# A change to a kernel

A Trainium2 kernel in raw Bass. Each change is traced through the code before it is run; then its result is given, and at the end why.

## The inputs

The reference program's inputs, by name, type and shape:

~~~text
L0_attn_a_x: float32 [2, 512, 256]
L0_attn_a_block_values: float32 [128, 64, 64, 16]
L0_attn_a_cols: int32 [128]
L0_attn_a_rows: int32 [128]
L0_attn_b_Wq: float32 [2048, 256]
L0_attn_b_Wk: float32 [512, 256]
L0_attn_b_Wv: float32 [512, 256]
L0_attn_b_Wo: float32 [256, 2048]
L0_attn_b_q_scale: float32 [128]
L0_attn_b_k_scale: float32 [128]
L0_ffn_gate_w: float32 [16, 256]
L0_ffn_w13: float32 [16, 352, 256]
L0_ffn_w2: float32 [16, 256, 176]
L0_ffn_sw13: float32 [704, 256]
L0_ffn_sw2: float32 [256, 352]
~~~

## The kernel

This version passes the check below. Parts that the changes do not touch are left out, as marked.

~~~python
from contextlib import ExitStack
import concourse.bass as bass
from concourse import mybir
F32 = mybir.dt.float32
F32R = mybir.dt.float32r
BF16 = mybir.dt.bfloat16
I32 = mybir.dt.int32
ALU = mybir.AluOpType
ACT = mybir.ActivationFunctionType
AX_X = mybir.AxisListType.X
P = 128
B, C, D = 2, 512, 256
NT = B * C // P
GC = C // P
KH = D // P
NBLK, BS, KS = 128, 64, 16
NCB = C // BS
NST = KS // 2
XPITCH = 272
M = D // 2
# ... lines 21 to 23 left out
NPE, ND = 5, 3
OB, DB, RING = 8, 8, 6
# ... lines 26 to 29 left out
NSH = len(SHARED)
NTILE = NSH + NRT
HALF = B * C // 2
HT = NT // 2
# ... lines 34 to 38 left out
TOFF = [P * sum(NQ - i for i in range(k)) for k in range(NQ + 1)]
# ... lines 40 to 47 left out
def layernorm_factors(tag, cm, pm, order, parts):
    stats, moments, var_eps, rstd, X, xn = (pm[n] for n in ("stats", "moments", "var_eps", "rstd", "X", "xn"))
    s = {n: cm(f"{tag}_{n}") for n in ("stats_done", "moments_done", "var_ready", "rstd_ready", "xn_ready")}
# ... lines 51 to 55 left out
    def through(part):
        return sum(len(positions(i)) for i in range(part + 1))
    def variances(v, part):
        cols = parts[part]
# ... lines 60 to 63 left out
        v.tensor_scalar(var_eps[:, cols], moments[:, cols, 1], LN_EPS, None, ALU.add).then_inc(s["var_ready"], 1)
    def powers(g, part):
        cols = parts[part]
        g.wait_ge(s["var_ready"], part + 1)
        g.tensor_tensor(rstd[:, cols], var_eps[:, cols], pm["minus_half"][:, cols], ALU.pow)\
         .then_inc(s["rstd_ready"], 1)
    def normalize(v, part):
        v.wait_ge(s["rstd_ready"], part + 1)
        for n in positions(part):
            v.tensor_scalar(xn[:, n, :], X[:, order[n], :], moments[:, n, 0:1], rstd[:, n:n + 1],
                            ALU.subtract, ALU.mult).then_inc(s["xn_ready"], 1)
    return dict(statistics=statistics, variances=variances, powers=powers, normalize=normalize,
                xn_ready=s["xn_ready"], order=order, last=len(parts) - 1,
                ready_order=[n for part in range(len(parts)) for n in positions(part)])
def layernorm_engines(tag, factors, banks, fillers, added, ctx, nc, cm, pm, ps):
    sb = lambda n, s, d: ctx.enter_context(nc.sbuf_tensor(f"{tag}_{n}", s, d))
# ... lines 80 to 82 left out
    def low_half(v, half, parts=range(KH)):
        for kh in parts:
            b = half * KH + kh
            v.wait_ge(s["xt_hi_done"], b + 1)
            dst = slice(half * HALF, half * HALF + HALF)
            v.tensor_tensor(xt_lo[:, kh, dst], banks[b][:], xt_hi[:, kh, dst].bitcast(F32),
                            ALU.subtract).then_inc(s["xt_lo_done"], 1)
    def tensor(t, half):
        if half == 1:
            added(t)
        for done in range(HT * half, HT * half + HT):
            n = factors["ready_order"][done]
            cols = slice((n - HT * half) * P, (n - HT * half + 1) * P)
            t.wait_ge(factors["xn_ready"], done + 1)
            for kh in range(KH):
                m = t.transpose(banks[half * KH + kh][:, cols], xn[:, n, kh * P:(kh + 1) * P], pm["ident"][:])
                if done == HT * half + HT - 1:
# ... lines 100 to 102 left out
    def scalar(a, halves=range(2)):
        for b in range(halves[0] * KH, halves[-1] * KH + KH):
            half, kh = divmod(b, KH)
            a.wait_ge(s["xt_ready"], b + 1)
            a.activation(xt_hi[:, kh, half * HALF:half * HALF + HALF], banks[b][:], ACT.Copy)\
# ... lines 108 to 110 left out
def first_ffn_weights(tag, cm, pm, prefetched):
    hi, lo, raw = pm["first_hi"][:], pm["first_lo"][:], pm["first_w"][:, 0:FIRST_W2]
    hi_done, lo_done = cm(f"{tag}_w13_hi_done"), cm(f"{tag}_w13_lo_done")
    def round_high(a):
        prefetched(a)
        a.activation(hi, raw, ACT.Copy).then_inc(hi_done, 1)
    def low(g):
        g.wait_ge(hi_done, 1)
        g.tensor_tensor(lo, raw, hi.bitcast(F32), ALU.subtract).then_inc(lo_done, 1)
    return dict(round=round_high, low=low, hi=hi, lo=lo, hi_done=hi_done, lo_done=lo_done)
def conv_phase(nc, cm, pm, ps, ins, following, prefetch, first_weights):
    with ExitStack() as ctx:
        sb = lambda n, s, d: ctx.enter_context(nc.sbuf_tensor(f"cv_{n}", s, d))
        NW = NCB * NCB
        CHUNK = OB * P
        DROW = ND * BS
        NDC = NBLK // DB
        shared = sb("shared", [P, 3 * DB * DROW], F32)
        raw_d = [shared[:, i * DB * DROW:(i + 1) * DB * DROW].rearrange("p (n f) -> p n f", n=DB) for i in (2, 0, 1)]
        X0, XA, XB, X1 = range(4)
        LG = GC // 2
        xs = [shared[:, b * DB * DROW:b * DB * DROW + LG * 4 * M].rearrange("p (n s m) -> p n s m", n=LG, s=4) for b in range(B)]
        xh = [shared[:, b * DB * DROW + LG * 4 * M:(b + 1) * DB * DROW].rearrange("p (n t) -> p n t", n=LG) for b in range(B)]
        xc_hi, xc_lo = (sb(f"xc_{part}", [P, NCB // 2, B, 3, SPITCH], F32R) for part in ("hi", "lo"))
        xp = sb("xp", [P, NCB // 2, B, XPITCH], F32)
# ... lines 136 to 141 left out
        NLOW = NW // 4
        ws_hi, ws_lo = ([pm["held"][:, (2 * i + part) * NLOW * BS:(2 * i + part + 1) * NLOW * BS]
                         .rearrange("p (w o) -> p w o", w=NLOW) for i in range(2)] for part in range(2))
        ws_hi += [sb("ws_hi2", [P, NLOW, BS], F32R)[:]]
        ws_lo += [sb("ws_lo2", [P, NLOW, BS], F32R)[:]]
# ... lines 147 to 153 stand in the diff
        line = sb("line", [1, 2, NBLK], I32)
        line_f = sb("line_f", [1, 2, NBLK], F32)
        line_sum, line_high = sb("line_sum", [1, NBLK], F32), sb("line_high", [1, 2, NBLK], F32)
        line_pair = sb("line_pair", [1, NBLK], I32)
        pair = sb("pair", [P, 1], F32)
        high = sb("high", [P, 1], F32)
        pair_iota, pair_iota_f = sb("pair_iota", [P, NW], I32), sb("pair_iota_f", [P, NW], F32)
        onehot = sb("onehot", [P, NW], F32)
        ones = pm["ones"]
        spare = pm["spare"]
        zeros = pm["zeros"]
        any_high = sb("any_high", [1, 1], I32)
        stats, moments = sb("stats", [P, NT, 6], F32), sb("moments", [P, NT, 2], F32)
        var_eps, rstd = sb("var_eps", [P, NT], F32), sb("rstd", [P, NT], F32)
        s = {n: cm(f"cv_{n}") for n in (
# ... lines 169 to 175 stand in the diff
        raw_d_in = [cm(f"cv_raw_d_in{i}") for i in range(3)]
        X = pm["X"]
        EARLY, WARM = 11, 16
        BANKS = 3
        P2_BANK = 3
        SB = BS // OB
        FIR = NST
        ADDED_ORDER = ((5, 0), (7, 0), (FIR + 2, 0), (5, 1), (FIR + 2, 1), (7, 1), (FIR + 3, 0), (6, 0), (FIR + 3, 1), (6, 1))
        LAST_PRODUCTS = ((5, 0), (FIR + 2, 0), (FIR + 2, 1), (FIR + 3, 0), (FIR + 3, 1), (6, 0), (7, 0), (5, 1), (6, 1), (7, 1))
        LAST_OF = ((FIR + 3, 1), (7, 0), (7, 1))
# ... lines 186 to 208 stand in the diff
                    sp.wait_ge(s["summed"], c - RING + 1)
                sp.dma_start(raw[c % RING], ins["wconv"][c]).then_inc(raw_in[c % RING], 16)
            def input_half(b):
                part = slice(b * GC, (b + 1) * GC)
                sp.dma_start(X[:, part, :].rearrange("p n t -> p (n t)"),
                             ins["x_tiles"][:, b * GC * D:(b + 1) * GC * D]).then_inc(x_in[b], 16)
            sp.dma_start(colrow[:, 0:1], ins["cols"].rearrange("(n a) -> n a", a=1)).then_inc(s["cr_in"], 16)
# ... lines 216 to 218 left out
            sp.dma_start(line[:, 0, :], ins["cols"].rearrange("(a n) -> a n", a=1)).then_inc(s["line_in"], 16)
# ... lines 220 to 225 left out
            for c in range(6, NPE * SB):
                bank_blocks(c)
            prefetch[0](sp)
        def scalar(a):
            def round_input(i):
                if i == 0:
                    a.wait_ge(s["pads_ready"], 3)
                a.wait_ge(s["x_parts"], 3 * (i // 4 + 1))
                dst, src = copies(i)
                a.activation(dst(xc_hi), src, ACT.Copy).then_inc(s["xc_hi_done"], 1)
            def round_banks(st, banks=range(SB)):
# ... lines 237 to 254 stand in the diff
                if SLOT[f] in (0, 2):
                    a.wait_ge(s["ws_free"], NPE + 2)
                a.activation(row_part(ws_hi[SLOT[f]], r), row_part(low_of(f), r), ACT.Copy).then_inc(s["ws_hi_done"], 1)
            a.wait_ge(s["fill_ready"], 2)
            a.activation(spare[:], ones[:], ACT.Copy)
            round_banks(0, range(0, 5))
            for i in range(3):
                round_banks(0, range(5 + i, 6 + i))
                round_input(i)
# ... lines 264 to 275 stand in the diff
            for f, r in ADDED_ORDER:
                round_sums(f, r)
            first_weights["round"](a)
            a.activation(spare[:], ones[:], ACT.Silu)
        def gpsimd(g):
            g.iota(pair_iota[:], pattern=[[NW // 2, 2], [NCB // 2, 2], [NCB, NCB // 2], [1, NCB // 2]], base=0,
# ... lines 282 to 286 left out
            for x in (xc_hi, xc_lo):
                g.memset(x[:].rearrange("p c b s m -> p (c b s) m")[:, :, 0:FT - 1].bitcast(F32), 0.0).then_inc(s["pads_ready"], 1)
            g.memset(xp[:].rearrange("p c b t -> p (c b) t")[:, :, 0:KS - 1], 0.0).then_inc(s["pads_ready"], 1)
# ... lines 290 to 295 left out
            def clear_sums(parts):
                for q in parts:
                    g.memset(acc[:, :, q * NW // ZEROED:(q + 1) * NW // ZEROED, :], 0.0).then_inc(s["acc_zeroed"], 1)
            def powers(b):
                part = slice(b * GC, (b + 1) * GC)
                g.wait_ge(s["var_ready"], b + 1)
                g.tensor_tensor(rstd[:, part], var_eps[:, part], pm["minus_half"][:, part], ALU.pow)\
                 .then_inc(s["rstd_ready"], 1)
            def differences(b):
                x = xs[b]
                g.wait_ge(s["xn_ready"], GC * b + LG)
# ... lines 307 to 338 stand in the diff
            clear_sums(range(0, 3))
            powers(0)
            g.wait_ge(s["pads_ready"], 3)
            differences(0)
            powers(1)
            differences(1)
            clear_sums(range(3, ZEROED))
# ... lines 346 to 373 stand in the diff
                    added_pair_sums(i, r)
            first_weights["low"](g)
            following["powers"](g, 0)
            following["powers"](g, 1)
        def rows_of(r):
            return X[:].rearrange("p (b g) (m h) -> p g h b m", b=B, h=2)[:, r]
        def add_phases(v, r, closed, done, batch=slice(0, B)):
            v.wait_ge(s["conv_done"], closed)
            dst = rows_of(r)[:, :, batch, :]
            v.tensor_tensor(dst, dst, ps[4 + r][:].rearrange("p (h b m) -> p h b m", h=2, b=B)[:, :, batch, :], ALU.add)\
             .then_inc(s["x_added"], 1)
            v.wait_ge(s["x_added"], done)
        def add_common(v, r, closed, done):
            v.wait_ge(s["conv_done"], closed)
            dst = rows_of(r)
            both = ps[P2_BANK][:, r * D:(r + 1) * D].rearrange("p (b m) -> p b m", b=B).unsqueeze(1).to_broadcast([P, 2, B, M])
            v.tensor_tensor(dst, dst, both, ALU.add).then_inc(s["x_added"], 1)
            v.wait_ge(s["x_added"], done)
        def row_statistics(v, r, batches=range(B)):
            following["statistics"](v, [following["order"].index(b * GC + r) for b in batches])
        def last_rows(v, low_half):
            low_half(v, 0)
            for b in range(B):
                add_phases(v, 1, GC + 1, 6 + b, slice(b, b + 1))
# ... lines 398 to 401 left out
        def vector(v):
# ... lines 403 to 409 left out
            v.scalar_tensor_tensor(out=pair[:], in0=colrow_f[:, 0:1], scalar=float(NCB), in1=colrow_f[:, 1:2],
                                   op0=ALU.mult, op1=ALU.add).then_inc(s["pair_part"], 1)
            v.tensor_tensor(high[:], colrow_f[:, 0:1], colrow_f[:, 1:2], ALU.max).then_inc(s["pair_part"], 1)
            v.wait_ge(s["pair_part"], 2)
            v.tensor_scalar(onehot[:], pair_iota_f[:], pair[:, 0:1], None, ALU.is_equal).then_inc(s["onehot_ready"], 1)
            v.tensor_scalar(high[:], high[:], float(NCB // 2), None, ALU.is_ge).then_inc(s["pair_ready"], 1)
# ... lines 416 to 430 stand in the diff
                return nc.values_load_multi_w_load_instructions(
                    line_pair[0:1, d * DB:(d + 1) * DB], engines=[mybir.EngineType.DVE], min_val=0, max_val=NW - 1,
                    skip_runtime_bounds_check_because="columns and rows are numbers of channel blocks, 0 to 7 each")[1]
            def add_block(i, pairs):
                d, n = divmod(i, DB)
                if n == 0:
                    v.wait_ge(raw_d_in[d % 3], 16 * (d // 3 + 1))
                for k in range(2):
                    part = slice(k * BS // 2, (k + 1) * BS // 2)
                    dst = acc[:, :, bass.ds(pairs[n], 1), part].rearrange("p e a f -> p e (a f)")
                    src = raw_d[d % 3][:, n, :].rearrange("p (e f) -> p e f", e=ND)[:, :, part]
                    add = v.tensor_tensor(dst, dst, src, ALU.add)
                    add._wait_ge(s["added"], i * 2 + k + 1)
                    add.then_inc(s["added"], 1)
            def statistics(b):
                v.wait_ge(x_in[b], 16)
                for n in range(b * GC, (b + 1) * GC):
                    v.bn_stats(stats[:, n, :], X[:, n, :]).then_inc(s["stats_done"], 1)
            def variances(b):
                for n in range(b * GC, (b + 1) * GC):
                    v.wait_ge(s["stats_done"], n + 1)
                    v.bn_aggr(moments[:, n, :], stats[:, n, :]).then_inc(s["moments_done"], 1)
                v.wait_ge(s["moments_done"], (b + 1) * GC)
                part = slice(b * GC, (b + 1) * GC)
                v.tensor_scalar(var_eps[:, part], moments[:, part, 1], LN_EPS, None, ALU.add)                 .then_inc(s["var_ready"], 1)
            def normalize(b):
                v.wait_ge(s["rstd_ready"], b + 1)
                for n in range(b * GC, (b + 1) * GC):
                    g = n - b * GC
                    if g < LG:
                        dst, src = xs[b][:, g, X0::X1, :], X[:, n, :].rearrange("p (m h) -> p h m", h=2)
                    else:
                        dst, src = xh[b][:, g - LG, :], X[:, n, :]
                    v.tensor_scalar(dst, src, moments[:, n, 0:1], rstd[:, n:n + 1],
                                    ALU.subtract, ALU.mult).then_inc(s["xn_ready"], 1)
            def split_input(i):
                dst, src = copies(i)
                v.wait_ge(s["xc_hi_done"], i + 1)
                v.tensor_tensor(dst(xc_lo), src, dst(xc_hi).bitcast(F32), ALU.subtract).then_inc(s["xc_lo_done"], 1)
            low_banks(0, range(0, 2))
# ... lines 471 to 474 left out
            low_banks(0, range(2, 3))
            v.wait_ge(s["cr_conv"], 3)
            v.scalar_tensor_tensor(out=line_sum[:], in0=line_f[:, 0, :], scalar=float(NCB // 2), in1=line_f[:, 1, :],
                                   op0=ALU.mult, op1=ALU.add).then_inc(s["cr_conv"], 1)
            for n, step in enumerate((NW // 4, NLOW - NCB // 2)):
                v.tensor_scalar(line_high[:, n, :], line_f[:, n, :], float(NCB // 2), float(step), ALU.is_ge, ALU.mult)\
                 .then_inc(s["cr_conv"], 1)
            low_banks(0, range(3, 4))
            v.wait_ge(s["cr_conv"], 6)
            v.tensor_tensor(line_sum[:], line_sum[:], line_high[:, 0, :], ALU.add).then_inc(s["cr_conv"], 1)
            normalize(0)
            v.wait_ge(s["cr_conv"], 7)
            v.tensor_tensor(line_pair[:], line_sum[:], line_high[:, 1, :], ALU.add).then_inc(s["cr_conv"], 1)
            low_banks(0, range(4, 5))
            statistics(1)
            variances(1)
            low_banks(0, range(5, 6))
            normalize(1)
            for i in range(2):
                low_banks(0, range(6 + i, 7 + i))
                split_input(i)
            for i in range(2, 8):
                low_banks(1, range(i - 2, i - 1))
                split_input(i)
            low_banks(1, range(6, 7))
            v.sem_inc(s["added"], 2)
            v.wait_ge(s["cr_conv"], 8)
            pairs = load_pairs(0)
            v.wait_ge(s["acc_zeroed"], ZEROED)
# ... lines 504 to 522 stand in the diff
                add_phases(v, r, n + 1, n + 1)
                row_statistics(v, r)
            following["variances"](v, 0)
            for r in range(LG):
                add_common(v, r, 3, 3 + r)
            following["normalize"](v, 0)
# ... lines 529 to 532 left out
        def tensor(t):
            t.wait_ge(s["fill_ready"], 1)
            def open_accumulators(steps):
                for n in steps:
                    t.matmul(ps[P2_BANK + n % (GC + 1)][:], zeros[:, 0:P], zeros[:], start=n <= GC, stop=False)
            open_accumulators(range(EARLY))
            t.wait_ge(s["pair_ready"], 1)
            t.wait_ge(s["fill_ready"], 2)
            t.matmul(ps[0][0:1, 0:1], high[:, 0:1], ones[:, 0:1], start=True, stop=True).then_inc(s["count_ready"], 1)
            open_accumulators(range(EARLY, WARM))
            t.sem_inc(s["ws_free"], 2)
            def sum_bank(st, q):
# ... lines 545 to 551 stand in the diff
                m.then_inc(s["summed"], 1)
            def products(f, c, r):
                w = pair_index(c, 2 * r)
                if f >= FIR:
                    stream, tap, bank = X0, 2 * (f - FIR), ps[P2_BANK][:, r * D:(r + 1) * D]
# ... lines 557 to 559 left out
                hi, lo = (x[:, c, :, stream, tap:tap + M] for x in (xc_hi, xc_lo))
                w_hi, w_lo = (x[SLOT[f]][:, w:w + 2, :].rearrange("p c o -> p (c o)") for x in (ws_hi, ws_lo))
                last = c == NCB // 2 - 1 and (f, r) in LAST_OF
                for n, (lhs, rhs) in enumerate(((w_hi, hi), (w_lo, hi), (w_hi, lo))):
                    m = t.matmul(bank, lhs, rhs, start=False, stop=last and n == 2)
                if last:
                    m.then_inc(s["conv_done"], 1)
            def high_products(st):
                tap = 2 * (st // 2)
                for c in range(NCB):
                    for r in range(GC):
# ... lines 571 to 577 stand in the diff
                            t.matmul(ps[4 + r][:], sums, row, start=False, stop=False)
                            continue
                        for x in (xc_hi, xc_lo):
                            common, part = (x[:, c, :, stream, tap:tap + M].bitcast(F32) for stream in (X0, (XA, XB)[h]))
# ... lines 582 to 591 stand in the diff
                t.matmul(ps[4 + r][:, 0:1], zeros[:, 0:P], zeros[:, 0:1], start=False, stop=True)\
# ... lines 593 to 604 stand in the diff
                        following["turn"](t)
                    for c in range(NCB // 2):
                        products(f, c, r)
            def sum_and_convolve(st, woven):
                done = 0
# ... lines 610 to 619 stand in the diff
            def paced(f):
                return [units(f, slice(lo, hi)) for lo, hi in ((0, 0), (0, 0), (0, 2), (2, 2), (2, 4), (4, 4), (4, 6), (6, 8))]
            t.wait_ge(s["onehot_ready"], 1)
            t.wait_ge(s["flag_ready"], 1)
            flag = t.value_load(any_high[0:1, 0:1], min_val=0, max_val=1)
            for st in range(2):
                for q in range(SB):
# ... lines 627 to 633 stand in the diff
            sum_and_convolve(2, paced(1))
            finish_products(1)
            first = [units(FIR, slice(4 * i, 4 * i + 4)) for i in range(2)] + [[]] * (SB - 2)
            sum_and_convolve(3, [a + b for a, b in zip(first, paced(2))])
            finish_products(2)
# ... lines 639 to 645 stand in the diff
            convolve_added()
    def ended(e):
        e.wait_ge(s["conv_done"], GC + 1)
    def added(t):
        t.wait_ge(s["x_added"], 7)
    return dict(finish=last_rows, added=added, turned=True), ended, (sync, scalar, gpsimd, vector, tensor)
def attention_weights(cm, pm):
# ... lines 653 to 658 left out
        both = raw[:].rearrange("p (k f) -> p k f", k=KH)
        return both[:, :, 0:REP * HD], both[:, :, REP * HD:(REP + 2) * HD]
    def round_kv(a, raw):
        a.activation(kv_hi, views(raw)[1], ACT.Copy).then_inc(s["wkv_hi_done"], 1)
    def round_q(a, raw):
        a.activation(q_hi, views(raw)[0], ACT.Copy).then_inc(s["wq_hi_done"], 1)
    def low_kv(p, raw, g):
        p.wait_ge(s["wkv_hi_done"], g + 1)
        p.tensor_tensor(kv_lo, views(raw)[1], kv_hi.bitcast(F32), ALU.subtract).then_inc(s["wkv_lo_done"], 1)
    def low_q(p, raw, g):
        p.wait_ge(s["wq_hi_done"], g + 1)
        p.tensor_tensor(q_lo, views(raw)[0], q_hi.bitcast(F32), ALU.subtract).then_inc(s["wq_lo_done"], 1)
    return dict(parts=(q_hi, q_lo, kv_hi, kv_lo), s=s, round_kv=round_kv, round_q=round_q, low_kv=low_kv, low_q=low_q)
def ffn_phase(nc, cm, pm, ps, ins, tag, factors, turn_banks, unfinished, prefetched, following, qkv, first_weights, ended, closing, out):
    with ExitStack() as ctx:
        sb = lambda n, s, d: ctx.enter_context(nc.sbuf_tensor(f"{tag}_{n}", s, d))
        xt_hi, xt_lo, xt_hi_done, xt_done, ln = layernorm_engines(tag, factors, [ps[i] for i in turn_banks], 0 if unfinished["turned"] else 2, unfinished["added"],
# ... lines 676 to 696 left out
        logit_rows = slice(SHARED[0], SHARED[0] + NE)
# ... lines 698 to 708 left out
        X = pm["X"]
        pg, pu, py = ps[0:4:2], ps[1:4:2], ps[4:8]
# ... lines 711 to 713 left out
        def in_set(x, k):
            blocks = x.rearrange("p (a b c) -> p a b c", a=2, b=2)
            return blocks[:, :, k] if closing[0] == (0, 2) else blocks[:, k]
        def sync(sp):
            def load(m, slot, w13, w2, rows):
                sp.dma_start(wraw[slot][:, 0:KH * 2 * rows], w13).then_inc(w_in[slot], 16)
                sp.dma_start(wraw[slot][0:rows, WC:WC + D], w2).then_inc(w_in[slot], 16)
# ... lines 721 to 737 left out
            if out is not None:
                for n, q in enumerate(closed):
                    sp.wait_ge(s["x_added"], n + 1)
                    b, g0 = divmod(2 * q, GC)
# ... lines 742 to 744 left out
        def gate_up_weights(m, slot, rows, gu, k):
# ... lines 746 to 751 left out
            if isinstance(m, int) and m == 0:
                return out_rows, [first_weights[part][:, first:first + out_rows] for part in ("hi", "lo")]
            return out_rows, [x[slot][:, first:first + out_rows] for x in (w_hi, w_lo)]
        def columns_of(m, rows):
            return FIRST_W2 if isinstance(m, int) and m == 0 else KH * 2 * rows
        def columns(part):
            return (slice(0, HALF), 0) if part is None else (slice(part * HALF // 2, (part + 1) * HALF // 2), part)
# ... lines 759 to 762 left out
        def scalar(a):
            def round_w13(m, slot, use, rows, reuse):
                if use is not None:
                    a.wait_ge(w_in[slot], 32 * (use - (slot == 0)))
# ... lines 767 to 775 left out
            def silu(n, half, rows, reuse, part=None):
                cols, _ = columns(part)
# ... lines 778 to 780 left out
                a.activation(act[half][0:rows, cols], pg[half][0:rows, cols], ACT.Silu).then_inc(s["act_done"], 1)
            def round_h(n, half, slot, rows, reuse, part=None):
                cols, k = columns(part)
# ... lines 784 to 786 left out
                a.activation(h_hi[slot][0:rows, cols], h_f[half][0:rows, cols], ACT.Copy).then_inc(s["h_hi_done"], 1)
# ... lines 788 to 791 left out
            def round_last():
                a.wait_ge(s["last_w_in"], 32)
                for cols in (slice(0, WC), slice(WC, WC + D)):
                    a.activation(last_hi[:, cols], last_raw[:, cols], ACT.Copy).then_inc(s["last_hi_done"], 1)
            def tile(m, par, u0, next_use, rows, next_rows, opened=False):
# ... lines 797 to 807 left out
                if isinstance(m, int) and m == NSH - 1:
                    a.wait_ge(s["gate_t"], TOKEN_WEIGHTS + 1)
                    a.activation(gate_rows[:, 0:HALF], pg[0][:], ACT.Copy).then_inc(s["gate_rows_ready"], 1)
# ... lines 811 to 823 left out
            with a.Fori(0, NRT // 2 - 1) as i:
                for u in range(2):
                    par = (NSH + u) % 2
# ... lines 827 to 846 left out
        def gpsimd(g):
            ended(g)
            g.memset(prob[:], -1.0).then_inc(s["sentinels_ready"], 1)
            def low_w13(m, slot, rows):
                g.wait_ge(s["w13_hi_done"], m + 1)
                n = columns_of(m, rows)
                g.tensor_tensor(w_lo[slot][:, 0:n], raw_views(m, slot, rows)[0], w_hi[slot][:, 0:n].bitcast(F32),
                                ALU.subtract).then_inc(s["w13_lo_done"], 1)
# ... lines 855 to 863 left out
            def scale_set(n, half, st, part=None):
                cols, k = columns(part)
                gates = in_set(gate_rows[:], st)
                g.wait_ge(s["act_done"], n + 1 + k)
                if part is None:
                    dst, src = (x[half][:].rearrange("p (a c) -> p a c", a=2) for x in (scaled, act))
                else:
                    dst, src, gates = scaled[half][:, cols], act[half][:, cols], gates[:, part]
                g.tensor_tensor(dst, src, gates, ALU.mult).then_inc(s["scaled_done"], 1)
# ... lines 873 to 887 left out
            g.wait_ge(factors["xn_ready"], NT)
# ... lines 889 to 910 left out
        def add_tokens(v, n):
            q = closed[n]
            v.wait_ge(s["y_ready"], n + 1)
            dst = X[:, order[2 * q]:order[2 * q] + 2, :].rearrange("p t d -> p (t d)")
            v.tensor_tensor(dst, dst, py[q][:], ALU.add).then_inc(s["x_added"], 1)
# ... lines 916 to 924 left out
        def vector(v):
            unfinished["finish"](v, ln["low_half"])
            ln["low_half"](v, 1)
            step = s["gate_v"]
            def spread(x, n=NE):
                return x[:].unsqueeze(2).to_broadcast([P, NT, n])
            def gate_shift():
                v.wait_ge(s["gate_t"], LOGITS + 1)
                logits = py[3][:, 0:NT * NE].rearrange("p (t e) -> p t e", t=NT)
                v.tensor_reduce(lmax[:], logits, AX_X, ALU.max).then_inc(step, 1)
                v.wait_ge(step, 1)
                v.tensor_tensor(lsh[:], logits, spread(lmax), ALU.subtract).then_inc(step, 1)
            def gate_softmax():
                v.wait_ge(s["gate_a"], EXPONENTS)
                v.tensor_reduce(lsum[:], lexp[:], AX_X, ALU.add).then_inc(step, 1)
                v.wait_ge(step, 3)
                v.reciprocal(lrec[:], lsum[:]).then_inc(step, 1)
                v.wait_ge(step, 4)
                v.wait_ge(s["sentinels_ready"], 1)
                v.tensor_tensor(prob[:, :, 0:NE], lexp[:], spread(lrec), ALU.mult).then_inc(step, 1)
                v.wait_ge(step, 5)
                for t in range(NT):
                    v.max(top8[:, t, :], prob[:, t, 0:NE]).then_inc(step, 1)
            def gate_select():
                v.wait_ge(step, 5 + NT)
                v.memset(top8[:, :, TOPK:8], -1.0).then_inc(step, 1)
                v.wait_ge(step, 6 + NT)
                for t in range(NT):
                    v.match_replace(out=rest[:, t, :], in_to_replace=top8[:, t, :], in_values=prob[:, t, :],
                                    imm_value=0.0).then_inc(step, 1)
                v.wait_ge(step, 6 + 2 * NT)
                v.tensor_tensor(sel[:], prob[:, :, 0:NE], rest[:, :, 0:NE], ALU.subtract).then_inc(step, 1)
            def gate_weights():
                v.wait_ge(step, 7 + 2 * NT)
                v.tensor_reduce(ssum[:], sel[:], AX_X, ALU.add).then_inc(step, 1)
                v.wait_ge(step, 8 + 2 * NT)
                v.tensor_scalar(ssum[:], ssum[:], 1e-20, None, ALU.add).then_inc(step, 1)
                v.wait_ge(step, 9 + 2 * NT)
                v.reciprocal(srec[:], ssum[:]).then_inc(step, 1)
                v.wait_ge(step, 10 + 2 * NT)
                v.tensor_tensor(sel[:], sel[:], spread(srec), ALU.mult).then_inc(step, 1)
                v.wait_ge(step, 11 + 2 * NT)
                v.tensor_copy(comb[:], sel[:].unsqueeze(2).to_broadcast([P, NT, P // NE, NE]))\
                 .then_inc(s["comb_ready"], 1)
            def hidden(n, half, rows, routed, part=None):
                cols, k = columns(part)
                if routed:
                    v.wait_ge(s["scaled_done"], n - (2 * NSH - 1) + k)
                    src = scaled
                else:
                    v.wait_ge(s["act_done"], n + 1)
                    src = act
# ... lines 977 to 981 left out
            def low_hidden(n, half, slot, rows, part=None):
                cols, k = columns(part)
                v.wait_ge(s["h_hi_done"], n + 1 + k)
                v.wait_ge(s["h_ready"], n + 1 + k)
                v.tensor_tensor(h_lo[slot][0:rows, cols], h_f[half][0:rows, cols],
                                h_hi[slot][0:rows, cols].bitcast(F32), ALU.subtract).then_inc(s["h_lo_done"], 1)
# ... lines 988 to 1151 left out
    def added(t):
        t.wait_ge(s["x_added"], 4)
    return dict(finish=last_tokens, added=added, turned=False), ended_ffn, (sync, scalar, gpsimd, vector, tensor)
def attention_phase(nc, cm, pm, ps, ins, factors, unfinished, qkv, following, prefetch, first_weights, ended):
    with ExitStack() as ctx:
        sb = lambda n, s, d: ctx.enter_context(nc.sbuf_tensor(f"at_{n}", s, d))
# ... lines 1158 to 1185 left out
        X = pm["X"]
# ... lines 1187 to 1192 left out
        T_CUTS = (0, TOFF[1], TOFF[2], TOFF[4])
# ... lines 1194 to 1215 left out
        def scalar(a):
# ... lines 1217 to 1227 left out
            def round_values(g, banks=range(4)):
                for q in banks:
                    kv = kv_bank(g, q)[:].rearrange("p (t f) -> p t f", t=2)
                    a.activation(v_hi[:, 2 * q:2 * q + 2, :], kv[:, :, HD:2 * HD], ACT.Copy).then_inc(s["v_hi_done"], 1)
            def query(g, u):
                a.wait_ge(s["q_ready"], g * NU + (u + 1))
                a.activation(qsq[:, u % 2, :], ps[Q_BANK][:], ACT.Square).then_inc(s["qsq_done"], 1)
                a.activation(qt_hi[:, u % 2, :], ps[Q_BANK][:], ACT.Copy).then_inc(s["qt_hi_done"], 1)
            def round_keys(g, b):
                a.wait_ge(s["kt_ready"], g * B + (b + 1))
                a.activation(kt_hi[:, b, :], kt_bank(g, b)[:], ACT.Copy, scale=kq_scale[:, 0:1]).then_inc(s["kt_hi_done"], 1)
# ... lines 1239 to 1242 left out
            def output(g, u):
                a.wait_ge(s["o_ready"], g * NU + (u + 1))
                a.activation(ot_hi[:, u, :], ps[O_BANK][:], ACT.Copy).then_inc(s["ot_hi_done"], 1)
# ... lines 1246 to 1308 left out
        def gpsimd(p):
# ... lines 1310 to 1321 left out
            def low_output_weights(g, part):
                p.wait_ge(s["wo_hi_done"], g + 1)
                heads = slice(part * REP // 2, (part + 1) * REP // 2)
                cols = slice(heads.start * D, heads.stop * D)
# ... lines 1326 to 1351 left out
        def add_output(v, g, q, last=False):
            v.wait_ge(s["y_ready"], g * 4 + (q + 1))
            dst = X[:, 2 * q:2 * q + 2, :].rearrange("p t d -> p (t d)")
            v.tensor_tensor(dst, dst, ps[Y_BANKS[last][q]][:], ALU.add).then_inc(s["acc_free"], 1)
# ... lines 1356 to 1362 left out
        def vector(v):
# ... lines 1364 to 1403 left out
            def output_low(g, u):
                v.wait_ge(s["ot_hi_done"], g * NU + (u + 1))
                v.tensor_tensor(ot_lo[:, u, :], ps[O_BANK][:], ot_hi[:, u, :].bitcast(F32),
                                ALU.subtract).then_inc(s["ot_lo_done"], 1)
            def transposed_low(g, u, cuts):
                for c in cuts:
                    v.wait_ge(s["pt_hi_done"], g * 3 * NU + (3 * u + c + 1))
                    n = T_CUTS[c + 1] - T_CUTS[c]
                    dst = slice(T_CUTS[c], T_CUTS[c + 1])
# ... lines 1413 to 1525 left out
        def tensor(t):
# ... lines 1527 to 1602 left out
            def group_steps(g, ks, last, pending=False):
# ... lines 1604 to 1641 left out
                def values(u):
# ... lines 1643 to 1645 left out
                    for i in range(NQ):
                        if i < 3:
                            t.wait_ge(s["pt_lo_done"], g * 3 * NU + (3 * u + i + 1))
                        src = slice(TOFF[i], TOFF[i + 1])
# ... lines 1650 to 1740 left out
    def added(t):
# ... lines 1742 to 1746 left out
        sb = lambda n, s, d: ctx.enter_context(nc.sbuf_tensor(n, s, d))
        ps = [ctx.enter_context(nc.psum_tensor(f"bank{i}", [P, 512], F32)) for i in range(8)]
# ... lines 1749 to 1863 left out
~~~

## The check

Each version is built for the chip and then run in the instruction-level simulator with its race detector on. The run must end, and the outputs must be finite and agree with the reference within bounds. A version can fail by a data race, a semaphore race, a deadlock, NaN or inf, wrong values, a read of memory that it has not written, or a refusal by the build. The simulator fills memory that was never written with NaN and refuses most reads of bytes that still belong to an earlier tile.

## Change 1, to the kernel above

~~~diff
--- before.py
+++ after.py
@@ -147,7 +147,8 @@
         for part, w in enumerate((ws_hi, ws_lo)):
             w += [late[:, (2 * i + part) * CHUNK:(2 * i + part + 1) * CHUNK].rearrange("p (w o) -> p w o", w=NLOW)
                   for i in range(2)]
-        full = [sb(f"full{i}", [P, NW, BS], F32) for i in range(2)]
+        full = [sb(f"full{i}", [P, NW - NLOW, BS], F32) for i in range(2)]
+        lowf = [sb(f"lowf{i}", [P, NLOW, BS], F32) for i in range(3)]
         acc = sb("acc", [P, ND, NW, BS], F32)
         colrow = sb("colrow", [P, 2], I32)
         colrow_f = sb("colrow_f", [P, 2], F32)
@@ -169,7 +170,7 @@
             "fill_ready", "cr_in", "line_in", "const_done",
             "cr_conv", "pair_part", "pair_ready", "onehot_ready", "acc_zeroed", "added",
             "count_ready", "flag_ready", "stats_done", "moments_done", "var_ready", "rstd_ready", "xn_ready",
-            "pads_ready", "x_parts", "pair_sums", "pair_hi_done", "pair_lo_done", "xc_hi_done", "xc_lo_done", "summed", "ws_hi_done", "ws_lo_done", "ws_free", "conv_done",
+            "pads_ready", "x_parts", "upper_done", "pair_sums", "xc_hi_done", "xc_lo_done", "summed", "ws_hi_done", "ws_lo_done", "ws_free", "conv_done",
             "x_added")}
         raw_in = [cm(f"cv_raw_in{i}") for i in range(RING)]
         x_in = [cm(f"cv_x_in{b}") for b in range(B)]
@@ -186,23 +187,30 @@
         SLOT = {**{st: st % 2 for st in range(NPE)}, 5: 1, 6: 2, 7: 4, FIR: 2, FIR + 1: 2, FIR + 2: 3, FIR + 3: 0}
         ZEROED = 4
         LOW_PAIRS = [(c, r) for c in range(NCB // 2) for r in range(GC // 2)]
-        FIRST_BLOCKS = 14
-        BANK_BLOCKS = ((4,) * 8, (5,) * 8, (6, 6, 5, 5, 5, 5, 5, 5))
+        TAKEN_AT = {(2, 0): 3, (2, 2): 4, (2, 4): 5, (2, 6): 6, (3, 0): 7, (3, 2): 8, (3, 3): 9, (3, 5): 10, (3, 7): 11,
+                    (4, 1): 12, (4, 2): 13, (4, 4): 14, (4, 6): 15}
+        PAIR_AT = 4
+        ROUNDED = [(f, q) for st in range(NPE) for q0 in range(SB)
+                   for f, q in ([(st, q0)] + ([(FIR + st // 2 - 1, 0)] if st in (2, 4) and q0 == PAIR_AT else []))]
+        ROUNDED = {step: n for n, step in enumerate(ROUNDED + [("added", f, r) for f, r in ADDED_ORDER])}
         def pair_index(c, row):
             return c * (NCB // 2) + row + (c >= NCB // 2) * (NW // 4) + (row >= NCB // 2) * (NLOW - NCB // 2)
         def row_part(x, r):
             return x.rearrange("p (c i) f -> p c i f", c=NCB // 2)[:, :, 2 * r:2 * r + 2, :]
-        def piece_of(f, r):
-            return NPE * SB + ADDED_ORDER.index((f, r))
+        def rounded(f, q):
+            return ROUNDED[f, q] + 1
+        def rounded_added(f, r):
+            return ROUNDED["added", f, r] + 1
         def low_of(f):
-            return full[FIR % 2 if f == FIR + 2 else 1][:, 0:NLOW, :] if f >= FIR else acc[:, f - NPE, 0:NLOW, :]
-        def blocks_behind(st, q):
-            return FIRST_BLOCKS + sum(n for blocks in BANK_BLOCKS[:st - 2] for n in blocks) + sum(BANK_BLOCKS[st - 2][:q + 1])
+            return lowf[f - FIR - 1] if f >= FIR + 2 else acc[:, f - NPE, 0:NLOW, :]
         def copies(i):
             b, k, par = i // 4, i // 2 % 2, i % 2
             lo = FT - 1 - k
             return (lambda x: x[k * BS:(k + 1) * BS, par::2, b, :, lo:lo + M],
                     xs[b][par * BS:(par + 1) * BS, :, X0:X1, :])
+        def upper_rows(b, k, par):
+            lo = KS - 1 - 2 * k
+            return xp[k * BS:(k + 1) * BS, par::2, b, lo:lo + D], xh[b][par * BS:(par + 1) * BS, :, :]
         def sync(sp):
             def bank_blocks(c):
                 if c >= RING:
@@ -237,18 +245,23 @@
                 slot = st % 2
                 if 0 in banks:
                     a.wait_ge(s["ws_free"], st + 1)
-                    if st >= 2:
-                        a.wait_ge(s["pair_sums"], SB * (st // 2))
                     if st == 3:
-                        a.wait_ge(s["pair_lo_done"], 1)
+                        a.wait_ge(s["pair_sums"], SB)
+                    if st == 4:
+                        a.wait_ge(s["ws_lo_done"], rounded(FIR, 0))
                 for q in banks:
                     a.wait_ge(s["summed"], st * SB + q + 1)
                     sums, cols = ps[(st * SB + q) % BANKS][:].rearrange("p (w o) -> p w o", o=OB), slice(q * OB, (q + 1) * OB)
-                    a.activation(full[slot][:, :, cols], sums, ACT.Copy)
+                    a.activation(full[slot][:, :, cols], sums[:, NLOW:NW, :], ACT.Copy)
+                    a.activation(lowf[st % 3][:, :, cols], sums[:, 0:NLOW, :], ACT.Copy)
                     a.activation(ws_hi[slot][:, :, cols], sums[:, 0:NLOW, :], ACT.Copy).then_inc(s["ws_hi_done"], 1)
             def round_pair(i):
                 a.wait_ge(s["pair_sums"], SB * (i + 1))
-                a.activation(ws_hi[SLOT[FIR + i]], full[1][:, 0:NLOW, :], ACT.Copy).then_inc(s["pair_hi_done"], 1)
+                a.activation(ws_hi[SLOT[FIR + i]], lowf[(2 * i + 1) % 3][:], ACT.Copy).then_inc(s["ws_hi_done"], 1)
+            def turned_upper_rows(b):
+                for k in range(2):
+                    dst, src = upper_rows(b, k, 1 - k)
+                    a.activation(dst, src, ACT.Copy).then_inc(s["upper_done"], 1)
             def round_sums(f, r):
                 if f >= FIR:
                     a.wait_ge(s["pair_sums"], 2 * SB + 2 * (f - FIR - 2) + r + 1)
@@ -264,12 +277,15 @@
             for i in range(3, 8):
                 round_banks(1, range(i - 3, i - 2))
                 round_input(i)
+                if i % 4 == 3:
+                    a.wait_ge(s["xn_ready"], GC * (i // 4 + 1))
+                    turned_upper_rows(i // 4)
             round_banks(1, range(5, 8))
             for st in range(2, NPE):
-                round_banks(st, range(2))
+                round_banks(st, range(PAIR_AT + 1))
                 if st % 2 == 0:
                     round_pair(st // 2 - 1)
-                round_banks(st, range(2, SB))
+                round_banks(st, range(PAIR_AT + 1, SB))
             a.wait_ge(s["ws_free"], NPE + 1)
             a.wait_ge(s["summed"], NPE * SB)
             a.wait_ge(s["added"], 2 + 2 * NBLK)
@@ -307,32 +323,35 @@
                 g.tensor_tensor(x[:, :, XB, :], x[:, :, X1, :], x[:, :, X0, :], ALU.subtract).then_inc(s["x_parts"], 1)
                 g.tensor_tensor(x[:, :, XA, 1:M], x[:, :, X1, 0:M - 1], x[:, :, X0, 1:M], ALU.subtract).then_inc(s["x_parts"], 1)
                 g.tensor_tensor(x[:, :, XA, 0:1], xp[:, 0:LG, b, 0:1], x[:, :, X0, 0:1], ALU.subtract).then_inc(s["x_parts"], 1)
-            def upper_rows(b):
+            def straight_upper_rows(b):
                 g.wait_ge(s["xn_ready"], GC * (b + 1))
                 for k in range(2):
-                    for par in range(2):
-                        lo = KS - 1 - 2 * k
-                        g.wait_ge(s["x_parts"], 3 * B + 4 * b + 2 * k + par)
-                        g.tensor_copy(xp[k * BS:(k + 1) * BS, par::2, b, lo:lo + D], xh[b][par * BS:(par + 1) * BS, :, :])\
-                         .then_inc(s["x_parts"], 1)
+                    dst, src = upper_rows(b, k, k)
+                    g.tensor_copy(dst, src).then_inc(s["upper_done"], 1)
             def tap_blocks(d):
                 if d in (1, 2):
                     g.wait_ge(s["xc_lo_done"], 4 * d)
-                    g.wait_ge(s["x_parts"], 3 * B + 4 * d)
+                    g.wait_ge(s["upper_done"], 4 * B)
                 if d >= 3:
                     g.wait_ge(s["added"], 2 + 2 * DB * (d - 2))
                 g.dma_start(raw_d[d % 3], ins["wtaps"][d].rearrange("p (n f) -> p n f", n=DB)).then_inc(raw_d_in[d % 3], 16)
+            def low_bank(st, q):
+                cols = slice(q * OB, (q + 1) * OB)
+                g.wait_ge(s["ws_hi_done"], rounded(st, q))
+                g.tensor_tensor(ws_lo[SLOT[st]][:, :, cols], lowf[st % 3][:, :, cols], ws_hi[SLOT[st]][:, :, cols].bitcast(F32),
+                                ALU.subtract).then_inc(s["ws_lo_done"], 1)
             def pair_sums(i, q):
                 cols = slice(q * OB, (q + 1) * OB)
-                g.wait_ge(s["ws_hi_done"], (2 * i + 1) * SB + q + 1)
-                g.tensor_tensor(full[1][:, 0:NLOW, cols], full[1][:, 0:NLOW, cols], full[0][:, 0:NLOW, cols], ALU.add)\
-                 .then_inc(s["pair_sums"], 1)
+                even, odd = (lowf[(2 * i + k) % 3][:, :, cols] for k in range(2))
+                g.wait_ge(s["ws_lo_done"], rounded(2 * i + 1, q))
+                g.tensor_tensor(odd, odd, even, ALU.add).then_inc(s["pair_sums"], 1)
             def low_pair(i):
-                g.wait_ge(s["pair_hi_done"], i + 1)
-                g.tensor_tensor(ws_lo[SLOT[FIR + i]], full[1][:, 0:NLOW, :], ws_hi[SLOT[FIR + i]].bitcast(F32), ALU.subtract)\
-                 .then_inc(s["pair_lo_done"], 1)
+                slot = SLOT[FIR + i]
+                g.wait_ge(s["ws_hi_done"], rounded(FIR + i, 0))
+                g.tensor_tensor(ws_lo[slot], lowf[(2 * i + 1) % 3][:], ws_hi[slot].bitcast(F32), ALU.subtract)\
+                 .then_inc(s["ws_lo_done"], 1)
             def added_pair_sums(i, r):
-                other = full[0][:, 0:NLOW, :] if i == 2 else acc[:, 1, 0:NLOW, :]
+                other = lowf[1][:] if i == 2 else acc[:, 1, 0:NLOW, :]
                 g.tensor_tensor(row_part(low_of(FIR + i), r), row_part(acc[:, 0 if i == 2 else 2, 0:NLOW, :], r),
                                 row_part(other, r), ALU.add).then_inc(s["pair_sums"], 1)
             g.wait_ge(s["flag_ready"], 1)
@@ -346,28 +365,23 @@
             g.wait_ge(s["rstd_ready"], B)
             tap_blocks(0)
             for b in range(B):
-                upper_rows(b)
-            g.wait_ge(s["x_parts"], 7 * B)
-            for q in range(4):
+                straight_upper_rows(b)
+            for q in range(5):
                 pair_sums(0, q)
-            tap_blocks(1)
-            for q in range(4, 6):
+            for d in (1, 2):
+                tap_blocks(d)
+            for q in range(5, SB):
                 pair_sums(0, q)
-            tap_blocks(2)
-            for q in range(6, SB):
-                pair_sums(0, q)
-            d = 3
             for st in range(2, NPE):
                 for q in range(SB):
+                    low_bank(st, q)
                     if st == 3:
                         pair_sums(1, q)
-                    while d < NDC and DB * (d - 2) <= blocks_behind(st, q):
-                        tap_blocks(d)
-                        d += 1
-                    if st % 2 == 0 and q == 1:
+                    if st % 2 == 0 and q == PAIR_AT:
                         low_pair(st // 2 - 1)
-            g.wait_ge(s["ws_hi_done"], NPE * SB)
-            g.wait_ge(s["pair_lo_done"], 2)
+                    if (st, q) in TAKEN_AT:
+                        tap_blocks(TAKEN_AT[st, q])
+            g.wait_ge(s["ws_lo_done"], rounded(NPE - 1, SB - 1))
             g.wait_ge(s["added"], 2 + 2 * NBLK)
             for i in (2, 3):
                 for r in range(LG):
@@ -416,15 +430,13 @@
             v.wait_ge(s["count_ready"], 1)
             v.tensor_scalar(any_high[:], ps[0][0:1, 0:1], 0.5, None, ALU.is_ge).then_inc(s["flag_ready"], 1)
             def low_banks(st, banks=range(SB)):
-                slot = st % 2
                 for q in banks:
-                    v.wait_ge(s["ws_hi_done"], st * SB + q + 1)
-                    v.tensor_tensor(ws_lo[slot][:, :, q * OB:(q + 1) * OB],
-                                    ps[(st * SB + q) % BANKS][:].rearrange("p (w o) -> p w o", o=OB)[:, 0:NLOW, :],
-                                    ws_hi[slot][:, :, q * OB:(q + 1) * OB].bitcast(F32),
-                                    ALU.subtract).then_inc(s["ws_lo_done"], 1)
+                    cols = slice(q * OB, (q + 1) * OB)
+                    v.wait_ge(s["ws_hi_done"], rounded(st, q))
+                    v.tensor_tensor(ws_lo[SLOT[st]][:, :, cols], lowf[st % 3][:, :, cols],
+                                    ws_hi[SLOT[st]][:, :, cols].bitcast(F32), ALU.subtract).then_inc(s["ws_lo_done"], 1)
             def low_sums(f, r):
-                v.wait_ge(s["ws_hi_done"], piece_of(f, r) + 1)
+                v.wait_ge(s["ws_hi_done"], rounded_added(f, r))
                 v.tensor_tensor(row_part(ws_lo[SLOT[f]], r), row_part(low_of(f), r),
                                 row_part(ws_hi[SLOT[f]].bitcast(F32), r), ALU.subtract).then_inc(s["ws_lo_done"], 1)
             def load_pairs(d):
@@ -504,19 +516,13 @@
             for i in range(2):
                 add_block(i, pairs)
             low_banks(1, range(7, 8))
-            more = load_pairs(1)
-            for i in range(2, FIRST_BLOCKS):
-                add_block(i, pairs if i < DB else more)
-            done, pairs = FIRST_BLOCKS, more
-            for st in range(2, NPE):
-                for q in range(SB):
-                    low_banks(st, range(q, q + 1))
-                    end = done + BANK_BLOCKS[st - 2][q]
-                    edge = -(-done // DB) * DB
-                    more = load_pairs(edge // DB) if edge < end else pairs
-                    for i in range(done, end):
-                        add_block(i, pairs if i < edge else more)
-                    done, pairs = end, more
+            for i in range(2, DB):
+                add_block(i, pairs)
+            for d in range(1, NDC):
+                pairs = load_pairs(d)
+                for i in range(d * DB, (d + 1) * DB):
+                    add_block(i, pairs)
+            v.wait_ge(s["ws_lo_done"], rounded(NPE - 1, SB - 1))
             for f, r in ADDED_ORDER:
                 low_sums(f, r)
             for n, r in enumerate((2, 3)):
@@ -545,7 +551,7 @@
                 c = st * SB + q
                 t.wait_ge(raw_in[c % RING], 16 * (c // RING + 1))
                 if c >= BANKS:
-                    t.wait_ge(s["ws_lo_done"], c - BANKS + 1)
+                    t.wait_ge(s["ws_hi_done"], rounded(*divmod(c - BANKS, SB)))
                 for o in range(OB):
                     m = t.matmul(ps[c % BANKS][:].rearrange("p (w o) -> p w o", o=OB)[:, :, o],
                                  raw[c % RING][:, o * P:(o + 1) * P], onehot[:], start=True, stop=True)
@@ -571,7 +577,7 @@
                         if c < NCB // 2 and r < GC // 2:
                             continue
                         w, h = pair_index(c, 2 * r), 1 - st % 2
-                        sums = (full[st % 2][:, w:w + 2, :] if st < NPE else acc[:, st - NPE, w:w + 2, :]).rearrange("p c o -> p (c o)")
+                        sums = (full[st % 2][:, w - NLOW:w - NLOW + 2, :] if st < NPE else acc[:, st - NPE, w:w + 2, :]).rearrange("p c o -> p (c o)")
                         if c >= NCB // 2:
                             base = 2 * tap + h
                             row = xp[:, c - NCB // 2, :, base:base + D].rearrange("p b (m h) -> p h b m", h=2)
@@ -582,10 +588,14 @@
                             t.matmul(ps[4 + r][:], sums, common.unsqueeze(1).to_broadcast([P, 2, B, M]), start=False, stop=False)
                             t.matmul(ps[4 + r][:, h * D:(h + 1) * D], sums, part, start=False, stop=False)
             def finish_products(st):
-                t.wait_ge(s["ws_lo_done"], (st + 1) * SB)
+                t.wait_ge(s["ws_lo_done"], rounded(st, SB - 1))
                 with t.If(flag != 0):
-                    t.wait_ge(s["ws_lo_done"], (st + 1) * SB)
+                    t.wait_ge(s["upper_done"], 4 * B)
                     high_products(st)
+                    if st == NPE - 1:
+                        t.wait_ge(s["added"], 2 + 2 * NBLK)
+                        for later in range(NPE, NST):
+                            high_products(later)
                 t.matmul(ps[4][:, 0:1], zeros[:, 0:P], zeros[:, 0:1], start=False, stop=False)\
                  .then_inc(s["ws_free"], 1)
             def close(r):
@@ -593,12 +603,8 @@
                  .then_inc(s["conv_done"], 1)
             def convolve_added():
                 for n, (f, r) in enumerate(LAST_PRODUCTS):
-                    t.wait_ge(s["ws_lo_done"], piece_of(f, r) + 1)
-                    if n < ND:
-                        with t.If(flag != 0):
-                            t.wait_ge(s["added"], 2 + 2 * NBLK)
-                            high_products(NPE + n)
-                    if n == ND - 1:
+                    t.wait_ge(s["ws_lo_done"], rounded_added(f, r))
+                    if n == 0:
                         for upper in (2, 3):
                             close(upper)
                     if n == len(LAST_PRODUCTS) - 1:
@@ -610,10 +616,10 @@
                 for q in range(SB):
                     sum_bank(st, q)
                     if q == 2:
-                        t.wait_ge(s["ws_lo_done"], st * SB)
+                        t.wait_ge(s["ws_lo_done"], rounded(st - 1, SB - 1))
                     for f, c, r in woven[q]:
                         if f >= FIR:
-                            t.wait_ge(s["pair_lo_done"], f - FIR + 1)
+                            t.wait_ge(s["ws_lo_done"], rounded(f, 0))
                         products(f, c, r)
             def units(f, part=slice(0, len(LOW_PAIRS))):
                 return [(f, c, r) for c, r in LOW_PAIRS[part]]
@@ -627,7 +633,6 @@
                     sum_bank(st, q)
             t.wait_ge(s["ws_lo_done"], SB)
             t.wait_ge(s["xc_lo_done"], 4 * B)
-            t.wait_ge(s["x_parts"], 3 * B + 4 * B)
             for u in units(0):
                 products(*u)
             finish_products(0)
@@ -639,7 +644,7 @@
             later = [[]] * (SB - 2) + [units(FIR + 1, slice(4 * i, 4 * i + 4)) for i in range(2)]
             sum_and_convolve(4, [a + b for a, b in zip(paced(3), later)])
             finish_products(3)
-            t.wait_ge(s["ws_lo_done"], NPE * SB)
+            t.wait_ge(s["ws_lo_done"], rounded(NPE - 1, SB - 1))
             for u in units(4):
                 products(*u)
             finish_products(4)
~~~

### Trace

1. Hunks in order.
- `full` shrinks to 48 pairs; three `lowf` buffers of 16 pairs are new.
- `pair_hi_done` and `pair_lo_done` go; `upper_done` is new.
- `TAKEN_AT`, `ROUNDED`, `low_of` and a shared `upper_rows` are defined.
- ScalarE: new waits, three copies per bank, `round_pair` on `ws_hi_done`, `turned_upper_rows` into `xp`.
- ScalarE order: `round_pair` follows bank 4.
- GpSimd: `straight_upper_rows`, `low_bank`, pair sums on `lowf`, new loop order.
- VectorE: `low_banks` reads `lowf` instead of PSUM; the add loop is flattened.
- TensorE: bank reuse waits on `ws_hi_done`; `full` index is `w - NLOW`; high products 5 to 7 move into `finish_products(4)`; `close` moves to n = 0; the `x_parts` wait goes.

2. Numbering. NW = 64, NLOW = 16, SB = 8, FIR = 8. `rounded` gives 1–8 (st 0), 9–16 (st 1), 17–21, (8,0) = 22, 23–25 (st 2), 26–33 (st 3), 34–38, (9,0) = 39, 40–42 (st 4), then 43–52 for the added sums. ScalarE issues banks 0–4, `round_pair`, banks 5–7 in st 2 and 4, so `ws_hi_done` counts the same way.

3. Can two engines' increments of `ws_lo_done` mix? VectorE gives 1–16. GpSimd's first, `low_bank(2, 0)`, follows `pair_sums(0, 7)`, which waits for 16. GpSimd gives 17–42, with `low_pair` at 22 and 39. VectorE resumes only after `v.wait_ge(s["ws_lo_done"], rounded(NPE - 1, SB - 1))` = 42. The handovers are fenced both ways. `upper_done` gets 4 from each engine and is only waited at `4 * B` = 8, the full total.

4. PSUM banks 0–2. Only ScalarE now reads the sums. c = 3 waits `rounded(0,0)` = 1, c = 24 waits `rounded(2,5)` = 23, c = 39 waits `rounded(4,4)` = 38. The increment sits on the third copy, and the Trainium skill, "PSUM — Partial Sum Buffer", states that the ScalarE queue is strict FIFO and that an engine-attached increment fires on completion. The bank is free when the count arrives.

5. `lowf` life cycle.
- `lowf[0]`: written in st 0, read by `low_banks(0)` and `pair_sums(0)`. Rewritten in st 3 after `ws_free` 4 (`finish_products(1)` waited `ws_lo_done` 16) and `pair_sums` 8. `pair_sums(1, q)` has odd = `lowf[0]`, even = `lowf[2]`, and waits `rounded(3, q)`, its own `low_bank` read. `round_pair(1)` reads `lowf[0]` after `pair_sums` 16.
- `lowf[1]`: written in st 1; `pair_sums(0, q)` overwrites it after 9+q, the VectorE read. Rewritten in st 4 after `ws_lo_done` 22, that is `low_pair(0)`, which itself waited for `round_pair(0)`. `low_of(10)` = `lowf[1]` adds st 4's sums to `acc[0]` after the wait for 42.
- `lowf[2]`: written in st 2. `low_of(11)` = `lowf[2]` is overwritten after 42, which includes `low_pair(1)`, behind `round_pair(1)`, behind `pair_sums` 16.
Every buffer is written before it is read, and the operands match the old `full[0]` and `full[1]` roles.

6. Weight slots. `ws_hi[0]` is rewritten in st 2 after `ws_free` 3 and in st 4 after `ws_free` 5; `finish_products(2)` waited 25, covering GpSimd's reads. Slot 2 is rewritten by `round_pair(1)` after `ws_free` 5, which follows the FIR products woven into st 3. `low_bank` and `low_pair` write `ws_lo` behind the matching `ws_hi_done`, so they inherit these orders. All their operands are SBUF, legal for GpSimd.

7. Index into `full`. High pairs: c = 0, row 4 gives w = 16; c = 4, row 0 gives 32; c = 7, row 6 gives 62. `w - NLOW` runs 0 to 46, plus 2 is 48, inside the shape, and the copy takes `sums[:, NLOW:NW, :]`.

8. `xp` writers. GpSimd writes (k, par = k), ScalarE (k, 1−k): same partitions, different c indices, so disjoint bytes; all four combinations are covered per batch. For k = 1, lo = 13 overlaps pad columns 13–14; both engines passed `pads_ready` 3 earlier (`round_input(0)`, and before `differences(0)`). The old `x_parts` waits are gone from the GpSimd copies. Do they hit the read `xp[:, 0:LG, b, 0:1]`? That is column 0, and the writes start at 13 or 15, so there is no shared byte. The source `xh[b]` is behind `xn_ready` 4 and 8 on both engines. TensorE reads `xp` only in `high_products`, after `upper_done` 8 inside the `If`.

9. `shared` reuse. `raw_d[1]` is section 0 and `raw_d[2]` section 1. `tap_blocks(1)` waits `xc_lo_done` 4 and `upper_done` 8; `tap_blocks(2)` waits 8 and 8. That covers the readers of `xs` and `xh`. d = 3 waits `added` 18, d = 15 waits 210, i.e. the blocks of chunk d−3 in the same slot. `TAKEN_AT` issues 3 to 15 once each, in order.

10. A cycle?
- `tap_blocks(1)` needs ScalarE at i = 7, which needs `summed` 13, `x_parts` 6 and `xn_ready` 8; all come from earlier work.
- `pair_sums(0, 7)` needs `low_banks(1, 7)`, after two blocks of chunk 0, already loaded.
- VectorE's add loop needs only chunk d, and the `added` waits in GpSimd refer to chunks already issued.
- In st 3, q = 0 waits 22: ScalarE needs `summed` 21 and `pair_sums` 8, both met during st 2.
- In st 4, q = 2 waits 33, and q = 6 waits 39, which needs `summed` 37 and `pair_sums` 16.
- `finish_products(4)` with the flag set waits `added` 258; chunk 15 is issued at (4, 6), which needs only `ws_hi_done` 41. `ws_free` then reaches 7 for the slot 0 and 2 roundings.
Each wait resolves on work issued before it.

11. Earlier `close`. All high products now finish inside `finish_products(4)`, before `close(2)` and `close(3)` at n = 0, so `conv_done` 1 and 2 still mean banks 6 and 7 are complete. The remaining products have r in 0–1; their bank line for f < FIR is left out. `high_products(5..7)` read `acc` at w ≥ 16 after `added` 258, and nothing writes `acc` then.

12. Space. `full` was 32768 bytes per partition; `full` plus `lowf` is 24576 + 12288 = 36864, 4 KiB more. The total cannot be formed from the printed lines. One semaphore fewer is used.

13. Weighing. No unordered overlap, ambiguous wait, cycle or index fault was found. The riskiest new access is ScalarE's st 4 rewrite of `lowf[1]` against GpSimd's `low_pair(0)` read, closed by `a.wait_ge(s["ws_lo_done"], rounded(FIR, 0))`; next is the two-engine write of `xp`, disjoint by `par::2`. The residual risks are the extra 4 KiB and the left-out lines. The version is expected to pass.

Verdict before the run: it passes the check (chance of passing: 80 in 100).

### Result

The version failed with a data race.

~~~text
RaceCondition: Serialization hazard (Pool instruction with Q7 core 4 reading SBUF partitions 64-79 then Pool instruction with Q7 core 0 reading SBUF partitions 64-79): the earlier instruction is Pool instruction #27 and engine Pool is only synchronized with Pool instructions through #24 when the current instruction issues; two Q7 cores both reading, or both writing, the same 16 SBUF partitions at the same time can corrupt data and hang the Pool engine (seen on trn2 hardware). Make the Pool engine wait for the earlier instruction's completion before it issues the current one.
Earlier instruction:
I-1367 :  PL TensorTensor out=[dt.float32@cv_shared_set+1664:[[4608, 128], [512, 2]]] in=[dt.float32@cv_xp_set+272:[[2176, 128], [544, 2]], dt.float32@cv_shared_set+1536:[[4608, 128], [512, 2]]] op=AluOpType.subtract  update:S[cv_x_parts]++1
Current instruction:
I-1373 :  PL TensorCopy out=[dt.float32@cv_xp_set+139821:[[2176, 64], [1088, 2], [1, 256]]] in=[dt.float32@cv_shared_set+295936:[[4608, 64], [1, 512]]]  update:S[cv_upper_done]++1
~~~

## Trying a fix

The message pairs Pool #27, the last `XA` subtract of `differences(1)` on 128 partitions, with the k = 1 copy of `straight_upper_rows(0)`. Cores count from the operand's start: core 4 reads partitions 64-79 for #27, core 0 for the copy. The last useful wait, `rstd_ready` 2, covers only `powers(1)`, #24. The change dropped the `x_parts` waits before the copies. Two more pairs are open: `clear_sums(range(3, ZEROED))` and the copy both write 64-127, and full-width `pair_sums(0, 0)` follows the k = 1 copies without the old `x_parts` 7 * B wait. The repair waits for `x_parts` 6 and `acc_zeroed` 4 before the copies and for the copies afterwards. Since ScalarE shares `upper_done`, only its total, 8, proves Pool's four. Successive copies keep cores 0-3, so need none between.

~~~diff
--- before.py
+++ after.py
@@ -365,6 +365,9 @@
             g.wait_ge(s["rstd_ready"], B)
             tap_blocks(0)
+            g.wait_ge(s["x_parts"], 3 * B)
+            g.wait_ge(s["acc_zeroed"], ZEROED)
             for b in range(B):
                 straight_upper_rows(b)
+            g.wait_ge(s["upper_done"], 4 * B)
             for q in range(5):
                 pair_sums(0, q)
~~~

The first two waits finish every full-width Pool instruction before the shifted copies; the third finishes the copies before `pair_sums(0, 0)`. `x_parts` now totals 6, `acc_zeroed` 4 and `upper_done` 8, so each count is reachable and unambiguous. ScalarE's four `upper_done` increments need no pair sum, so the earlier wait closes no cycle. Later printed Pool instructions of this phase start at partition 0. The remaining risk is a different fault hidden behind this one, or a left-out line. Chance of passing: 86 in 100.

The patched version passed the check.

The run confirms that the three waits together suffice in the check; none was tested alone, and the patched version was not run on a chip. The patch cures the fault. It gives up an overlap: `pair_sums(0, 0)` to `pair_sums(0, 4)` now also wait for ScalarE's copies. The `upper_done` wait in `tap_blocks` becomes redundant. In the cause, "covers only `powers(1)`, #24" is too narrow: that wait covers Pool instructions through #24. Nor must the repair wait for `x_parts` 6: the `clear_sums` memset that brings `acc_zeroed` to 4 is issued after #27, so by the same counting the wait for `acc_zeroed` 4 covers #27 too.

## Why change 1 failed

The message gives the rule: two Q7 cores must not both read, or both write, the same 16 partitions at once. In the passing kernel, `g.wait_ge(s["x_parts"], 3 * B + 4 * b + 2 * k + par)` protected each copy. The Trainium skill, "GPSIMD Engine Reference", states that consecutive Pool instructions are no barrier between cores. On trn2 such overlaps have been seen to corrupt data and hang the engine; this version was not run on a chip.

The trace in hindsight. Step 8 reached the place and closed it wrongly: "The old `x_parts` waits are gone from the GpSimd copies … there is no shared byte." It assumed that a wait guards only overlapping bytes.

The removed waits said otherwise. The values 7 to 13 made each later copy wait for the GpSimd copy before it, though those copies write disjoint bytes. The first of them, 7, thereby also fenced the earlier `clear_sums` memset from the k = 1 copies. No step mentioned that the fence before `pair_sums` had gone too. A chain of same-engine waits without a data dependency called for another explanation, and the slice `xp[k * BS:(k + 1) * BS, ...]` shows the shifted start for k = 1.

Step 13's "No unordered overlap" inherits the error and names the wrong riskiest access. Step 10's "needs only `ws_hi_done` 41" leaves out the wait of chunk 15 for `added` 210, which step 9 gives and which closes no cycle.

To carry over. When a change removes waits of GpSimd on its own earlier instructions, check the partition ranges as well as the bytes. Where two GpSimd instructions put different cores on the same 16 partitions, both reading or both writing, as one that starts at partition 64 and one that covers all 128 can, the later must wait for the earlier's completion, even where no byte is shared.
